# A change to a kernel

A Trainium2 kernel in raw Bass. Each change is traced through the code before it is run; then its result is given, and at the end why.

## The inputs

The reference program's inputs, by name, type and shape:

~~~text
L0_attn_hidden_states: float32 [4, 512, 128]
L0_attn_Wq: float32 [128, 128]
L0_attn_bq: float32 [128]
L0_attn_Wqa: float32 [128, 16]
L0_attn_bqa: float32 [16]
L0_attn_Wk: float32 [128, 128]
L0_attn_bk: float32 [128]
L0_attn_Wka: float32 [128, 16]
L0_attn_bka: float32 [16]
L0_attn_Wt: float32 [128, 128]
L0_attn_bt: float32 [128]
L0_ffn_w_gate: float32 [352, 128]
L0_ffn_w_up: float32 [352, 128]
L0_ffn_w_down: float32 [128, 352]
L0_c: float32 [4, 128]
L0_wmod: float32 [128, 768]
L1_attn_W_in: float32 [2, 512, 128]
L1_attn_conv_w: float32 [2, 256, 4]
L1_attn_conv_b: float32 [2, 256]
L1_attn_W_x: float32 [2, 40, 256]
L1_attn_W_dt: float32 [2, 256, 8]
L1_attn_b_dt: float32 [2, 256]
L1_attn_A_log: float32 [2, 256, 16]
L1_attn_D: float32 [2, 256]
L1_attn_W_out: float32 [2, 128, 256]
L1_ffn_router_w: float32 [8, 128]
L1_ffn_w1: float32 [8, 128, 512]
L1_ffn_b1: float32 [8, 512]
L1_ffn_w2: float32 [8, 512, 128]
L1_ffn_b2: float32 [8, 128]
L1_c: float32 [4, 128]
L1_wmod: float32 [128, 768]
~~~

## The kernel

This version passes the check below. Parts that the changes do not touch are left out, as marked.

~~~python
from contextlib import ExitStack
import numpy as np
import concourse.bass as bass
from concourse import mybir
ALU = mybir.AluOpType
ACT = mybir.ActivationFunctionType
AX = mybir.AxisListType.X
F32 = mybir.dt.float32
BF16 = mybir.dt.bfloat16
U32 = mybir.dt.uint32
P = 128
B, S, D = 4, 512, 128
TB = S // P
# ... lines 14 to 20 left out
FF = 352
# ... lines 22 to 24 left out
ROUND_LOW = 2.0 ** 22 + 1.0
# ... lines 26 to 32 left out
E = 8
# ... lines 34 to 51 left out
def after(engine, semaphore, value):
    if not isinstance(value, int) or value > 0:
        engine.wait_ge(semaphore, value)
class Chain:
    def __init__(self, engine, sem):
        self.engine, self.sem, self.count = engine, sem, 0
# ... lines 58 to 63 left out
    def link(self, ins):
        self.need(self.mark(ins))
def adaln_kernel(nc, x_in, vecs_in, bt_in, b2_in, w_mod_in, w_attn_in, w_ffn_in, w_in_in, w_x_in, w_dt_in,
                 w_out_in, w_router_in, b1_in, w1_in, w2_in, xm_rows, out):
    with ExitStack() as ctx:
# ... lines 69 to 72 left out
        ps = ctx.enter_context(nc.psum_tensor("ps", [P, 8, 512], F32))
        ident = sb("ident", [P, P])
# ... lines 75 to 79 left out
        w_attn = sb("w_attn", [P, 5, D])
        x_tok = sb("x_tok", [P, NT, D])
        xn = sb("xn", [P, NT, D])
        hT = sb("hT", [P, T])
        silu_c = sb("silu_c", [P, 2 * B])
        mod_cols = sb("mod_cols", [P, 6, B])
        gates = sb("gates", [P, 4, B, D])
        shift_b = sb("shift_b", [P, B, D])
        scale_b = sb("scale_b", [P, B, D])
        stats = sb("stats", [P, NT, 6])
        mv = sb("mv", [P, NT, 2])
        std = sb("std", [P, NT])
        rstd = sb("rstd", [P, NT])
        nmr = sb("nmr", [P, NT])
        tmpA = sb("tmpA", [P, 4096])
        tmpB = sb("tmpB", [P, 4096])
        mqT, mkT = tmpA[:, 0:T], tmpA[:, T:2 * T]
        soft = tmpB[:, 0:T].rearrange("p (b s) -> p b s", b=B)
        weighted = tmpB[:, T:T + 512]
        wk_pooled = tmpB[:, T + 512:T + 1024].rearrange("p (b d) -> p b d", b=B)
        wt_pooled = tmpB[:, T + 1024:T + 1536].rearrange("p (b d) -> p b d", b=B)
        bt_gate = sb("bt_gate", [P, B, D])
        sc4 = sb("sc4", [P, 16, B])
        NQW = 6 * D + FF
        w_ffn = sb("w_ffn", [P, NQW])
        q_mag = sb("q_mag", [P, NQW])
        q_amax = sb("q_amax", [P, NQW // QB])
        q_scale = sb("q_scale", [P, 3, NQW // QB])
        q_inv = sb("q_inv", [P, 3, NQW // QB])
        big = sb("big", [P, 2 * IC * T])
        wgT = big[:, 0:2 * FF].rearrange("p (i f) -> p i f", i=2)
        wdT = big[:, 2 * FF:2 * FF + 3 * D].rearrange("p (k d) -> p k d", k=3)
        wd_gated = big[:, 2048:2048 + 3 * B * D].rearrange("p (b k d) -> p b k d", b=B, k=3)
        x4 = big[:, 4096:4096 + 2 * TB * D].rearrange("p (k t d) -> p k t d", k=2, t=TB)
        xqT = big[:, 5120:5120 + 2 * S].rearrange("p (k s) -> p k s", k=2)
        mag_x = big[:, 6144:6144 + TB * D]
        mag_h = big[:, 6656:6656 + 4 * FF].rearrange("p (k f) -> p k f", k=2)
        silu_g = tmpA[:, 0:4 * FF].rearrange("p (h t f) -> p h t f", h=2, t=2)
# ... lines 118 to 123 stand in the diff
            return hid[:, pair % 2, :, :].rearrange("p t f -> p (t f)")
        w_in = sb("w_in", [P, L, 2 * DI])
        w_x = sb("w_x", [P, L, IC, DR + 2 * NS])
        w_dt = sb("w_dt", [DR, L, DI])
        w_out = sb("w_out", [P, L, IC, D])
        a_neg = sb("a_neg", [P, L, IC, NS])
        uT = tmpA[:].rearrange("p (b i s) -> p b i s", b=B, i=IC)
        zT = tmpB[:].rearrange("p (b i s) -> p b i s", b=B, i=IC)
        dtT = big[:, 0:IC * T].rearrange("p (b i s) -> p b i s", b=B, i=IC)
        dtuT = big[:, IC * T:2 * IC * T].rearrange("p (b i s) -> p b i s", b=B, i=IC)
        SP = S + KC - 1
        XD, DTP = [4, 5], [6, 6, 6, 0]
        hs_all = sb("hs_all", [P, 2 * IC * S])
        hs = hs_all[:].rearrange("p (k i s) -> p k i s", k=2, i=IC)
        hc_all = sb("hc_all", [P, 4 * IC * S])
        mod_rows = hc_all[0:B, 0:6 * D].rearrange("p (j d) -> p j d", j=6)
        row_abs = hc_all[0:B, 6 * D:10 * D].rearrange("p (j d) -> p j d", j=4)
        row_sign = hc_all[0:B, 10 * D:14 * D].rearrange("p (j d) -> p j d", j=4)
        bc_parts = sb("bc_parts", [96, B, S], BF16)
        bc_mid = hs_all[0:2 * NS, 0:S].bitcast(BF16).rearrange("p (k s) -> p k s", k=2)
        bc_rest = hs_all[0:2 * NS, S:3 * S].rearrange("p (k s) -> p k s", k=2)
        dt_low = hs_all[0:DR, 3 * S:4 * S]
        splus = dtuT
        da = sb("da", [P, 2, IC, S])
        u_pad = hc_all[:, 0:2 * IC * SP].rearrange("p (b i s) -> p b i s", b=2, i=IC)
        hc = hc_all[:].rearrange("p (k i s) -> p k i s", k=4, i=IC)
        row_sel = sb("row_sel", [96, 2 * NS], BF16)
        dbu = sb("dbu", [P, 2, IC, S])
        c_row = sb("c_row", [P, 4, S])
        conv = c_row[:].rearrange("p (b i) s -> p b i s", b=2)
        y_sb = sb("y_sb", [P, IC, S])
        h1T = xn[:].rearrange("p t d -> p (t d)")
        DT_AT = [4, 8, 12]
        LAG = 3
        SHARE = [3, 6, 9, 12, 15]
        NORMAL = [n for n in range(NS) if n not in SHARE]
        ROWS_AHEAD, INC_AHEAD, OUT_AT, Y_AT, SKIP_AT = 3, 3, 5, 2, 8
        DA_BUF = {n: i % 2 for i, n in enumerate(NORMAL)}
# ... lines 162 to 173 left out
        def since(buf, n):
            return next(d for d in range(1, NS + 1) if buf.get((n - d) % NS) == buf[n])
# ... lines 176 to 249 left out
        q_x, q_h = ({n: sem(f"{n}_{of}") for n in ("q_scale", "q_divided", "q_mag", "q_rounded", "q_done")}
                    for of in ("x", "h"))
        f_wtr, f_wT, f_wd, f_xn, f_h = (sem(n) for n in ("f_wtr", "f_wT", "f_wd", "f_xn", "f_h"))
        f_tr, f_xqT, f_gu, f_silu, f_hid = (sem(n) for n in ("f_tr", "f_xqT", "f_gu", "f_silu", "f_hid"))
        f_htr, f_hqT, f_down, f_x = (sem(n) for n in ("f_htr", "f_hqT", "f_down", "f_x"))
# ... lines 255 to 279 left out
        def _(sp):
# ... lines 281 to 290 left out
            for dst, src in ((w_in, w_in_in), (w_x, w_x_in), (w_dt, w_dt_in), (w_out, w_out_in)):
                sp.dma_start(dst[:], src).then_inc(ld_mamba, 16)
            sp.wait_ge(f_wtr, 1)
            for dst, src in ((w_router[:], w_router_in), (b1[:], b1_in), *((b2_be[b * E:(b + 1) * E, :], b2_in[0, :, :]) for b in range(B))):
                sp.dma_start(dst, src).then_inc(ld_mamba, 16)
# ... lines 296 to 314 left out
        def _(pool):
# ... lines 316 to 319 left out
            nc.gpsimd.affine_select(out=ident[:], in_=ones[:], compare_op=ALU.is_equal, fill=0.0, base=0,
# ... lines 321 to 330 left out
            def divide(q, k, buf, slot):
                n = buf.shape[1] // QB
                pool.wait_ge(q["q_scale"], k + 1)
                nc.gpsimd.tensor_tensor(blocks(buf), blocks(buf), q_inv[:, slot, 0:n].unsqueeze(2).to_broadcast([P, n, QB]),
                                        ALU.mult).then_inc(q["q_divided"], 1)
            def rescale(q, k, buf, mag, slot):
                n = buf.shape[1] // QB
                pool.wait_ge(q["q_rounded"], k + 1)
                nc.gpsimd.tensor_tensor(blocks(buf), blocks(mag), q_scale[:, slot, 0:n].unsqueeze(2).to_broadcast([P, n, QB]),
                                        ALU.mult).then_inc(q["q_done"], 1)
            def modulate_x(b):
                pool.wait_ge(f_xn, b + 1)
                chain.link(nc.gpsimd.tensor_tensor(x4[:, b % 2, :, :], x4[:, b % 2, :, :],
                                                   scale_b[:, b, :].unsqueeze(1).to_broadcast([P, TB, D]), ALU.mult))
                nc.gpsimd.tensor_tensor(x4[:, b % 2, :, :], x4[:, b % 2, :, :],
                                        shift_b[:, b, :].unsqueeze(1).to_broadcast([P, TB, D]), ALU.add).then_inc(f_h, 1)
            divide(q_x, 0, w_ffn[:], 0)
            rescale(q_x, 0, w_ffn[:], q_mag[:], 0)
# ... lines 349 to 352 left out
            for b in range(B):
                pool.wait_ge(xn_ready, TB * (b + 1))
                xb = x_tok[:, b * TB:(b + 1) * TB, :]
                nc.gpsimd.tensor_tensor(xb, xb, bt_gate[:, b, :].unsqueeze(1).to_broadcast([P, TB, D]),
                                        ALU.add).then_inc(x_bias, 1)
# ... lines 358 to 367 left out
            for pair in range(2 * B + 1):
# ... lines 369 to 371 left out
                if pair < 2 * B:
                    divide(q_h, pair, hid_flat(pair), 1 + pair % 2)
                if pair:
                    rescale(q_h, pair - 1, hid_flat(pair - 1), mag_h[:, (pair - 1) % 2, :], 1 + (pair - 1) % 2)
# ... lines 376 to 380 left out
            for k in range(L * IC):
                ins = nc.gpsimd.tensor_scalar(diag_d[:, k, :], ident[:], vec(V_DV + k), None, ALU.mult)
# ... lines 383 to 430 left out
            chain.link(nc.gpsimd.tensor_tensor(gate_rest, score, aux[:, :, :, 2], ALU.subtract))
            chain.link(nc.gpsimd.tensor_copy(aux[:, :, :, 3], gate_rest))
            nc.gpsimd.tensor_tensor(aux[:, :, :, 4], gate_rest, aux[:, :, :, 3], ALU.subtract).then_inc(e_aux, 1)
            pool.wait_ge(e_hi, B)
            nc.gpsimd.tensor_tensor(x_rest, x_mod[:], x_parts[:, 0, :, :], ALU.subtract).then_inc(e_rest, 1)
            pool.wait_ge(e_rest, 1)
            pool.wait_ge(e_mid, 1)
            nc.gpsimd.tensor_tensor(x_parts[:, 2, :, :], x_rest, x_parts[:, 1, :, :], ALU.subtract).then_inc(e_lo, 1)
# ... lines 439 to 442 left out
            for e in range(E):
                if e == E - 2:
# ... lines 445 to 448 left out
                    nc.gpsimd.indirect_dma_start(out, bass.IndirectOffsetOnAxis(last_dst, 0), yl_sum, None,
                                                 compute_op=ALU.add).then_inc(added_last, 16)
                pool.wait_ge(e_list, e + 1)
                for b in range(B):
# ... lines 453 to 456 left out
                    nc.gpsimd.indirect_dma_start(out, bass.IndirectOffsetOnAxis(slot_row[:, e, b:b + 1], 0), yg[:, e % 2, b, :],
                                                 None, compute_op=ALU.add).then_inc(added[b], 16)
        @block.scalar
        def _(act):
            act.wait_ge(ld_vec, 16)
            nc.scalar.activation(silu_c[:], vec(V_CT, 2 * B), ACT.Silu).then_inc(c_ready, 1)
# ... lines 463 to 465 left out
            def magnitudes(q, k, buf, mag):
                act.wait_ge(q["q_divided"], k + 1)
                nc.scalar.activation(mag, buf, ACT.Abs, scale=ROUND).then_inc(q["q_mag"], 1)
            def gate_rows(layer, rows, gate):
                act.wait_ge(mod_mm, 2 + layer)
                nc.scalar.copy(mod_rows[:, rows, :], ps[0:B, 7, 0:(4 - 2 * layer) * D].rearrange("p (j d) -> p j d", d=D))
# ... lines 472 to 489 left out
            gate_rows(0, slice(0, 4), slice(0, 4, 3))
            modulated(2)
            modulated(3)
            for b in range(B):
                act.wait_ge(a_mq, b + 1)
                nc.scalar.activation(mqT[:, b * S:(b + 1) * S], ps[:, 4 + b, :], ACT.Identity,
                                     bias=vec(V_BQ)).then_inc(a_mqT, 1)
            keys(0)
            keys(1)
            exps(0, 0, 2)
            keys(2)
            keys(3)
            exps(0, 1, 2)
            magnitudes(q_x, 0, w_ffn[:], q_mag[:])
            act.wait_ge(mod_bc, 1)
            nc.scalar.copy(gates[:, 0, :, :], ps[:, 0:B, 0:D]).then_inc(mod_done, 1)
            act.wait_ge(a_pooled, B)
            exps(1, 0, 9)
            nc.scalar.copy(shift_b[:], ps[:, 0:B, D:2 * D])
            nc.scalar.activation(scale_b[:], ps[:, 0:B, 2 * D:3 * D], ACT.Identity, bias=1.0)
            nc.scalar.copy(gates[:, 1, :, :], ps[:, 0:B, 3 * D:4 * D]).then_inc(mod_done, 1)
            exps(1, 1, 9)
            act.preload_act_table(ACT.Sqrt)
            act.wait_ge(f_wtr, 1)
            nc.scalar.copy(wgT, ps[:, 4:6, 0:FF]).then_inc(f_wT, 1)
            nc.scalar.copy(wdT[:, 0:2, :], ps[:, 6, 0:2 * P].rearrange("p (k d) -> p k d", k=2)).then_inc(f_wT, 1)
            nc.scalar.copy(wdT[0:KD[2], 2, :], ps[0:KD[2], 6, 2 * P:3 * P]).then_inc(f_wT, 1)
            def deviations(g):
                ts = slice(g * NT // 2, (g + 1) * NT // 2)
                act.wait_ge(stat_ready, NT + (g + 1) * NT // 2)
                nc.scalar.activation(std[:, ts], mv[:, ts, 1], ACT.Sqrt, bias=eps[:, 0:1]).then_inc(std_ready, 1)
            def normalise_x(b):
                act.wait_ge(nmr_ready, b // 2 + 1)
                after(act, f_tr, b - 1)
                for j in range(TB):
                    t = b * TB + j
                    ins = nc.scalar.activation(x4[:, b % 2, j, :], x_tok[:, t, :], ACT.Identity, bias=nmr[:, t:t + 1],
                                               scale=rstd[:, t:t + 1])
                ins.then_inc(f_xn, 1)
# ... lines 529 to 539 stand in the diff
            normalise_x(0)
            normalise_x(1)
            deviations(1)
            act.preload_act_table(ACT.Silu)
            gate_rows(1, slice(4, 6), slice(0, 2))
            magnitudes(q_x, 1, x_flat(0), mag_x)
            act.wait_ge(mod_bc, 2)
            nc.scalar.copy(gates[:, 2:4, :, :].rearrange("p g (h k) d -> p h k g d", h=2),
                           ps[:, 6:8, :].rearrange("p h (k g d) -> p h k g d", k=2, g=2)).then_inc(mod_done, 1)
            evacuate_x(0)
            for pair in range(2 * B):
# ... lines 551 to 566 stand in the diff
            evacuate_hidden(2 * B - 1)
            act.wait_ge(stat_ready, 3 * NT)
            nc.scalar.activation(std[:], mv[:, :, 1], ACT.Sqrt, bias=eps[:, 0:1]).then_inc(std_ready, 1)
            act.preload_act_table(ACT.Silu)
            act.wait_ge(mod_col, 2)
            for b in range(B):
                act.wait_ge(norm_tr, B + b + 1)
                nc.scalar.activation(hT[:, b * S:(b + 1) * S], ps[:, b, :], ACT.Identity, bias=mod_cols[:, 2, b:b + 1],
                                     scale=mod_cols[:, 3, b:b + 1]).then_inc(hT_ready, 1)
            for l in range(L):
                q = sems[l]
                def softplus_exp(b):
                    act.wait_ge(q["m_abs"], b + 1)
                    nc.scalar.activation(splus[:, b, :, :], splus[:, b, :, :], ACT.Exp, scale=-1.0).then_inc(q["m_ln"], 1)
                def softplus_ln(b):
                    act.wait_ge(q["m_ln"], 2 * b + 1)
                    nc.scalar.activation(splus[:, b, :, :], splus[:, b, :, :], ACT.Ln, bias=1.0).then_inc(q["m_ln"], 1)
                if l:
                    act.wait_ge(c_sum, NS * B)
                for b in range(B + 2):
                    if b >= 2:
                        k = b % 2
                        act.wait_ge(q["m_xd"], b - 1)
                        after(act, q["m_dtp"], b - 2)
                        nc.scalar.copy(dt_low, ps[2 * NS:2 * NS + DR, XD[k], :]).then_inc(q["m_dtl"], 1)
                        nc.scalar.copy(bc_parts[0:2 * NS, b - 2, :], ps[0:2 * NS, XD[k], :]).then_inc(q["m_hi"], 1)
                    if b == B + 1:
                        softplus_ln(0)
                    if b < B:
                        act.wait_ge(q["m_in"], 2 * b + 1)
                        act.wait_ge(pad_ready, l + 1)
                        after(act, q["m_conv"], IC * (b - 1))
                        nc.scalar.copy(u_pad[:, b % 2, :, KC - 1:SP], ps[:, 0:2, :]).then_inc(q["m_u0"], 1)
                        after(act, q["m_u"], IC * (b - 1))
                        for i in range(IC):
                            ins = nc.scalar.activation(conv[:, b % 2, i, :], ps[:, i, :], ACT.Identity,
                                                       scale=vec(V_CW + (l * IC + i) * KC + KC - 1))
                        ins.then_inc(q["m_u0"], 1)
                    if b >= 2:
                        act.wait_ge(q["m_r1"], b - 1)
                        after(act, q["m_lo"], b - 3)
                        nc.scalar.copy(bc_mid[:, k, :], bc_rest[:, k, :]).then_inc(q["m_mid"], 1)
                        nc.scalar.copy(bc_parts[2 * NS:4 * NS, b - 2, :], bc_rest[:, k, :]).then_inc(q["m_mid"], 1)
                    if 0 < b <= B:
                        for i in range(IC):
                            act.wait_ge(q["m_conv"], IC * (b - 1) + i + 1)
                            nc.scalar.activation(uT[:, b - 1, i, :], conv[:, (b - 1) % 2, i, :], ACT.Silu,
# ... lines 614 to 620 left out
                    if b < B:
                        act.wait_ge(q["m_in"], 2 * b + 2)
                        nc.scalar.activation(zT[:, b, :, :], ps[:, 2:4, :], ACT.Silu).then_inc(q["m_z"], 1)
# ... lines 624 to 631 left out
                def store_h(b):
                    act.wait_ge(c_out, l * B + b)
                    cols = slice((b - 1) * S, b * S) if isinstance(b, int) else bass.ds((b - 1) * S, S)
                    nc.scalar.copy(h1T[:, cols], ps[:, OUT, :]).then_inc(c_h, 1)
                for b in turns(act, B):
                    for n in range(NS):
# ... lines 638 to 643 left out
                        nc.scalar.copy(c_row[:, n % 4, :], ps[:, CB, :]).then_inc(c_cs, 1)
# ... lines 645 to 648 left out
                        if n + ROWS_AHEAD in SHARE:
# ... lines 650 to 652 left out
                            nc.scalar.copy(b_row[:, shares(m) % 2, :], ps[:, CB, :]).then_inc(c_bs, 1)
# ... lines 654 to 658 left out
                if l + 1 < L:
                    act.preload_act_table(ACT.Silu)
# ... lines 661 to 670 left out
            for b in range(B):
                act.wait_ge(e_xm, b + 1)
                bank = ps[:, b, :].rearrange("p (t d) -> p t d", t=TB)
                nc.scalar.copy(x_mod[:, b * TB:(b + 1) * TB, :], bank)
                nc.scalar.copy(x_parts[:, 0, b * TB:(b + 1) * TB, :], bank).then_inc(e_hi, 1)
            act.wait_ge(e_rest, 1)
            nc.scalar.copy(x_parts[:, 1, :, :], x_rest).then_inc(e_mid, 1)
            def inputs(e):
                act.wait_ge(e_gather, e + 1)
                after(act, e_h, HC * (e - 1))
                for g in range(2):
                    ins = nc.scalar.copy(xg[:, e % 2, COL[2 * g]:COL[2 * g] + 2 * P], ps[:, XG, 2 * g * P:2 * (g + 1) * P])
# ... lines 683 to 685 left out
            nc.scalar.copy(xl, ps[:, YY + 1, 0:BE].rearrange("p (b e) -> p e b", b=B)).then_inc(l_xl, 1)
# ... lines 687 to 703 left out
        def _(pe):
# ... lines 705 to 714 left out
            def transposes(b):
                pe.wait_ge(xn_ready, TB * (b + 1))
                for j in range(TB):
                    mm = nc.tensor.transpose(ps[:, b, j * P:(j + 1) * P], xn[:, b * TB + j, :], ident[:])
# ... lines 719 to 749 left out
                project(b, a_mk, w_attn[:, 2, :], hT[:, b * S:(b + 1) * S])
            query_scores(2)
            query_scores(3)
            for b in range(2, B):
                project(b, a_mk, w_attn[:, 2, :], hT[:, b * S:(b + 1) * S])
            pe.wait_ge(mod_row, 1)
            for b in range(B):
                pe.wait_ge(a_mkT, b + 1)
                mm = nc.tensor.matmul(ps[:, b, :], ident[0:B, b:b + 1].to_broadcast([B, P]),
                                      mod_rows[:, 0:4, :].rearrange("p j d -> p (j d)"), start=True, stop=True)
            mm.then_inc(mod_bc, 1)
            for b in range(B):
                pe.wait_ge(a_pooled, b + 1)
                pe.wait_ge(a_mkT, b + 1)
                pe.wait_ge(a_exp_s, b + 1)
                project(4 + b, a_score, wk_pooled[:, b, :], mkT[:, b * S:(b + 1) * S])
            attended(0)
            attended(1)
            pe.wait_ge(q_x["q_done"], 1)
            pe.wait_ge(a_exp_s, 2 * B)
            for i in range(2):
                for k, n in enumerate(KD):
                    nc.tensor.transpose(ps[:, 4 + i, k * P:k * P + n], w_ffn[0:n, (3 * i + k) * D:(3 * i + k + 1) * D],
                                        ident[0:n, 0:n])
            for k, n in enumerate(KD):
                mm = nc.tensor.transpose(ps[0:n, 6, k * P:(k + 1) * P], w_ffn[:, 6 * D + k * P:6 * D + k * P + n], ident[:])
            mm.then_inc(f_wtr, 1)
            attended(2)
            attended(3)
            pe.wait_ge(ld_mod[1], 16)
            modulation_rows(1, 0, slice(2 * D, 3 * D))
            modulation_rows(1, D, slice(5 * D, 6 * D))
            modulation_cols(1, [0, 1, 3, 4], 7, 2 * D).then_inc(mod_mm, 1)
            pe.wait_ge(mod_row, 2)
            pe.wait_ge(mod_col, 2)
            pe.wait_ge(f_wT, 3)
            for b in range(B):
                mm = nc.tensor.matmul(ps[:, 6 + b // 2, (b % 2) * 2 * D:(b % 2 + 1) * 2 * D], ident[0:B, b:b + 1].to_broadcast([B, P]),
                                      mod_rows[:, 4:6, :].rearrange("p j d -> p (j d)"), start=True, stop=True)
# ... lines 789 to 798 stand in the diff
                pe.wait_ge(f_xqT, b + 1)
                after(pe, f_silu, pair)
# ... lines 801 to 807 stand in the diff
                pe.wait_ge(q_h["q_done"], pair + 1)
# ... lines 809 to 839 stand in the diff
            for b in range(B):
                pe.wait_ge(xn_ready, NT + TB * (b + 1))
                pe.wait_ge(f_x, 2 * B)
                for j in range(TB):
                    mm = nc.tensor.transpose(ps[:, b, j * P:(j + 1) * P], xn[:, b * TB + j, :], ident[:])
                mm.then_inc(norm_tr, 1)
            pe.wait_ge(ld_mamba, 96 + 32 * B)
            pe.wait_ge(consts, 7)
            for l in range(L):
                q = sems[l]
                src = [hT, h1T][l]
                def project_in(b, half):
                    if l:
                        pe.wait_ge(c_h, b + 1)
                    elif b == 0:
                        pe.wait_ge(hT_ready, B + 2 * (half + 1))
                    after(pe, q[["m_u0", "m_z"][half]], [2, 1][half] * b)
                    for i in range(IC):
                        mm = nc.tensor.matmul(ps[:, 2 * half + i, :], w_in[:, l, (2 * half + i) * P:(2 * half + i + 1) * P],
                                              src[:, b * S:(b + 1) * S], start=True, stop=True)
                    mm.then_inc(q["m_in"], 1)
                project_in(0, 0)
                for b in range(B + 2):
                    if b >= 2:
                        pe.wait_ge(q["m_dtl"], b - 1)
                        if b < B + 1:
                            after(pe, q["m_abs"], b - 2)
                        for i in range(IC):
                            mm = nc.tensor.matmul(ps[:, DTP[b - 2] + i, :], w_dt[:, l, i * P:(i + 1) * P], dt_low,
                                                  start=True, stop=True)
                        mm.then_inc(q["m_dtp"], 1)
                    if b < B:
                        project_in(b, 1)
                    if b + 1 < B:
                        project_in(b + 1, 0)
                    if 0 < b <= B:
                        pe.wait_ge(q["m_u"], IC * b)
                        after(pe, q["m_r1"], b - 2)
                        after(pe, q["m_dtl"], b - 2)
# ... lines 879 to 887 left out
                def add_state(at, n):
                    pe.wait_ge(c_hc, at + 1)
                    for i in range(IC):
                        mm = nc.tensor.matmul(ps[:, YS + i, :], ident[:], hc[:, n % 4, i, :], start=(n == 0),
                                              stop=(n == NS - 1))
                    mm.then_inc(c_sum, 1)
                def project_out(b):
# ... lines 895 to 897 left out
                    if l:
                        cols = slice(b * S, (b + 1) * S) if isinstance(b, int) else bass.ds(b * S, S)
                        mm = nc.tensor.matmul(ps[:, OUT, :], ident[:], hT[:, cols], start=False, stop=True)
# ... lines 901 to 946 left out
            for b in range(B):
                for j in range(TB):
                    mm = nc.tensor.transpose(ps[:, b, j * P:(j + 1) * P], h1T[:, (b * TB + j) * P:(b * TB + j + 1) * P],
                                             ident[:])
                mm.then_inc(m_back, 1)
            for b in range(B):
                pe.wait_ge(xn_ready, 2 * NT + TB * (b + 1))
                pe.wait_ge(m_x, B)
                for j in range(TB):
                    mm = nc.tensor.transpose(ps[:, b, j * P:(j + 1) * P], xn[:, b * TB + j, :], ident[:])
# ... lines 957 to 963 left out
            for c in range(TB):
                mm = nc.tensor.transpose(ps[0:BE, 5, c * P:(c + 1) * P],
                                         s_perm[:, c, :, :].rearrange("p b e -> p (b e)"), ident[:])
            mm.then_inc(e_str, 1)
            pe.wait_ge(hT_ready, 3 * B)
            for b in range(B):
                for j in range(TB):
                    mm = nc.tensor.transpose(ps[:, b, j * P:(j + 1) * P], hT[:, (b * TB + j) * P:(b * TB + j + 1) * P], ident[:])
                mm.then_inc(e_xm, 1)
            pe.wait_ge(e_slot, 1)
            for c in range(TB):
                mm = nc.tensor.transpose(ps[:, YY, c * BE:(c + 1) * BE], slot_be[:, c * P:(c + 1) * P], ident[0:BE, 0:BE])
# ... lines 976 to 993 left out
            def last_lists():
                pe.wait_ge(ld_last, 16)
                nc.tensor.transpose(ps[:, YY + 1, 0:BE], xl_rows, ident[0:BE, 0:BE]).then_inc(l_tr, 1)
                nc.tensor.matmul(ps[0:BE, YY, LG_AT:LG_AT + BE], last_at[:, 1:2].to_broadcast([BE, BE]), ident[0:BE, 0:BE],
# ... lines 998 to 1016 left out
            def last_outputs(e):
                own = slice(YL_AT + e, YL_AT + e + (B - 1) * E + 1, E)
                for c in range(HC):
                    src = gelu_last[:, c, :] if e == E - 1 else gelu[:, e % 2, c, 2 * P:2 * P + B]
                    mm = nc.tensor.matmul(ps[:, LIST, own], w2[:, e, c, :], src, start=(c == 0), stop=(c == HC - 1))
                return mm
            def outputs(e):
# ... lines 1024 to 1032 left out
                for pair in range(2):
                    after(pe, e_yd, 2 * e + pair - 1)
                    for j in range(2):
# ... lines 1036 to 1038 left out
                        if e == E - 2 and pair == 0 and j == 0:
                            pe.wait_ge(e_yld, 1)
                            nc.tensor.transpose(ps[0:BE, LIST, YLT_AT:YLT_AT + D], yl_cols, ident[:]).then_inc(e_yl, 1)
                    mm.then_inc(e_y, 1)
                    if e == E - 2 and pair == 0:
                        pe.wait_ge(e_yld, 2)
                        nc.tensor.matmul(ps[0:BE, LIST, 0:D], last_same, yl[:], start=True, stop=True).then_inc(e_yl, 1)
            pe.wait_ge(e_lo, 1)
            pe.wait_ge(e_aux, 1)
            pe.wait_ge(e_slot_tr, 1)
            gather(0)
            last_lists()
            pe.wait_ge(ld_w, 16 * 4)
            for e in range(E):
                hidden(e)
                if e + 2 == E:
                    last_hidden()
                if e + 1 < E:
                    gather(e + 1)
                outputs(e)
        @block.vector
        def _(dve):
            v = nc.vector
            chain = Chain(dve, dve_chain)
            def layer_norm_stats(first=0, count=NT):
                for t in range(first, first + count):
                    m = chain.mark(v.bn_stats(stats[:, t, :], x_tok[:, t, :]))
                for t in range(first, first + count):
                    chain.need(m - first - count + 1 + t)
                    v.bn_aggr(mv[:, t, :], stats[:, t, :]).then_inc(stat_ready, 1)
            def normalise(turn):
                dve.wait_ge(std_ready, turn)
                chain.link(v.reciprocal(rstd[:], std[:]))
                for t in range(NT):
                    v.tensor_scalar(xn[:, t, :], x_tok[:, t, :], mv[:, t, 0:1], rstd[:, t:t + 1], ALU.subtract,
                                    ALU.mult).then_inc(xn_ready, 1)
            def scales(q, buf, slot):
                n = buf.shape[1] // QB
                chain.link(v.tensor_reduce(q_amax[:, 0:n], buf.rearrange("p (n q) -> p n q", q=QB), AX, ALU.max,
                                           apply_absolute_value=True))
# ... lines 1079 to 1084 stand in the diff
                chain.link(v.scalar_tensor_tensor(buf, mag, ROUND_LOW, buf, ALU.max, ALU.add))
                v.scalar_tensor_tensor(mag, mag, ROUND_LOW, buf, ALU.max, ALU.subtract).then_inc(q["q_rounded"], 1)
            v.memset(da[:, :, :, 0:1], 0.0).then_inc(decay_zero, 1)
            for k in range(2):
                dve.wait_ge(ld_x[k], 16)
                layer_norm_stats(k * NT // 2, NT // 2)
            dve.wait_ge(mod_mm, 1)
            v.tensor_copy(mod_cols[:, 0, :], ps[:, 4, 0:B])
            v.tensor_scalar(mod_cols[:, 1, :], ps[:, 4, B:2 * B], 1.0, None, ALU.add).then_inc(mod_col, 1)
            normalise(1)
            def gate_signs(layer, rows):
                dve.wait_ge(mod_raw, 1 + layer)
                mine = slice(2 * layer, 2 * layer + 2)
                chain.link(v.tensor_scalar(row_sign[:, mine, :], mod_rows[:, rows, :], 0.0, 0.5, ALU.is_ge, ALU.subtract))
                v.scalar_tensor_tensor(mod_rows[:, rows, :], row_abs[:, mine, :], 2 * GATE_MIN, row_sign[:, mine, :],
                                       ALU.max, ALU.mult).then_inc(mod_row, 1)
            dve.wait_ge(ld_vec, 16)
            v.tensor_scalar(sc4[:, 0, 0:2], vec(V_BQA, 2), SCALE, None, ALU.mult)
            dve.wait_ge(ld_ffn, 16)
            scales(q_x, w_ffn[:], 0)
            gate_signs(0, slice(0, 4, 3))
            def pool_max(k, g, at):
                mine = slice(2 * g, 2 * g + 2)
                for b in range(2 * g, 2 * g + 2):
                    dve.wait_ge(a_score, k * B + b + 1)
                    m = chain.mark(v.reduce_max(sc4[:, at, b:b + 1], ps[:, 4 + b, :], AX))
                chain.need(m)
                chain.link(v.tensor_scalar(sc4[:, at, mine], sc4[:, at, mine], SCALE, sc4[:, 0, k:k + 1],
                                           ALU.mult, ALU.add))
                v.tensor_scalar(sc4[:, at + 1, mine], sc4[:, at, mine], -1.0, sc4[:, 0, k:k + 1],
                                ALU.mult, ALU.add).then_inc(a_bias, 1)
            def pool_sum(k, g, src, at):
                mine = slice(2 * g, 2 * g + 2)
                for b in range(2 * g, 2 * g + 2):
                    dve.wait_ge(a_exp_s, k * B + b + 1)
                    m = chain.mark(v.tensor_tensor_reduce(weighted, soft[:, b, :], src[:, b * S:(b + 1) * S], 1.0, 0.0,
                                                          ALU.mult, ALU.add, sc4[:, at + 3, b:b + 1]))
                    chain.need(m)
# ... lines 1123 to 1125 left out
                pool_sum(0, g, mqT, 1)
                for b in range(2 * g, 2 * g + 2):
                    v.tensor_scalar(wk_pooled[:, b, :], w_attn[:, 3, :], sc4[:, 6, b:b + 1], None,
                                    ALU.mult).then_inc(a_pooled, 1)
            def value_weights(g):
                pool_sum(1, g, mkT, 8)
                mine = slice(2 * g, 2 * g + 2)
                chain.link(v.tensor_tensor(sc4[:, 14, mine], sc4[:, 13, mine], sc4[:, 6, mine], ALU.mult))
                dve.wait_ge(mod_done, 1)
                for b in range(2 * g, 2 * g + 2):
                    chain.link(v.scalar_tensor_tensor(wt_pooled[:, b, :], w_attn[:, 4, :], sc4[:, 14, b:b + 1], ident[:],
                                                      ALU.mult, ALU.add))
                    v.tensor_tensor(wt_pooled[:, b, :], wt_pooled[:, b, :], gates[:, 0, b, :], ALU.mult).then_inc(a_pooled, 1)
            pool_max(0, 0, 1)
            pool_max(0, 1, 1)
            key_weights(0)
            key_weights(1)
            round_fp4(q_x, 0, w_ffn[:], q_mag[:])
            pool_max(1, 0, 8)
            pool_max(1, 1, 8)
            value_weights(0)
            value_weights(1)
            for b in range(B):
                dve.wait_ge(a_out, b + 1)
                dve.wait_ge(x_bias, b + 1)
                xb = x_tok[:, b * TB:(b + 1) * TB, :].rearrange("p t d -> p (t d)")
                v.tensor_tensor(xb, xb, ps[:, b, :], ALU.add).then_inc(a_x, 1)
                dve.wait_ge(a_x, b + 1)
                layer_norm_stats(b * TB, TB)
                if b % 2:
                    ts = slice((b - 1) * TB, (b + 1) * TB)
                    dve.wait_ge(std_ready, 2 + b // 2)
                    chain.link(v.reciprocal(rstd[:, ts], std[:, ts]))
                    v.scalar_tensor_tensor(nmr[:, ts], mv[:, ts, 0], -1.0, rstd[:, ts], ALU.mult, ALU.mult).then_inc(nmr_ready, 1)
            def scales_x(b):
                dve.wait_ge(f_h, b + 1)
                dve.wait_ge(q_x["q_done"], b + 1)
                scales(q_x, x_flat(b), 0)
# ... lines 1164 to 1170 stand in the diff
            own = mod_cols[:, 2:6, :].rearrange("p (j k) b -> p j k b", k=2)
            v.tensor_copy(own[:, :, 0, :], cols[:, :, 0, :])
            v.tensor_scalar(own[:, :, 1, :], cols[:, :, 1, :], 1.0, None, ALU.add).then_inc(mod_col, 1)
            gate_signs(1, slice(4, 6))
            round_fp4(q_x, 1, x_flat(0), mag_x)
            scales_x(1)
            for pair in range(2 * B):
# ... lines 1178 to 1184 stand in the diff
                scales(q_h, hid_flat(pair), 1 + pair % 2)
# ... lines 1186 to 1197 stand in the diff
            layer_norm_stats()
            dve.wait_ge(mod_done, 3)
            normalise(4)
            for l in range(L):
                q = sems[l]
                def softplus(b):
                    dve.wait_ge(q["m_ln"], 2 * b + 2)
                    dve.wait_ge(q["m_pos"], IC * (b + 1))
                    v.tensor_tensor(dtT[:, b, :, :], dtT[:, b, :, :], splus[:, b, :, :], ALU.add).then_inc(q["m_dt"], 1)
                if l:
                    dve.wait_ge(c_scan, B * NS)
                v.memset(u_pad[:, :, :, 0:KC - 1], 0.0).then_inc(pad_ready, 1)
                for b in range(B + 2):
                    if b >= 2:
                        k = b % 2
                        dve.wait_ge(q["m_hi"], b - 1)
                        after(dve, q["m_mid"], 2 * (b - 3))
                        after(dve, q["m_lo"], b - 3)
                        v.tensor_tensor(bc_rest[:, k, :], ps[0:2 * NS, XD[k], :], bc_parts[0:2 * NS, b - 2, :],
                                        ALU.subtract).then_inc(q["m_r1"], 1)
                        if b == B + 1:
                            if l == 0:
                                dve.wait_ge(a_exp, 1)
                                v.tensor_scalar(a_neg[:], a_neg[:], -1.0, None, ALU.mult).then_inc(a_ready, 1)
                            softplus(0)
                        dve.wait_ge(q["m_dtp"], b - 1)
                        for i in range(IC):
                            v.tensor_scalar(dtT[:, b - 2, i, :], ps[:, DTP[b - 2] + i, :], vec(V_BDT + l * IC + i), 0.0,
                                            ALU.add, ALU.max).then_inc(q["m_pos"], 1)
                    if b < B:
                        dve.wait_ge(q["m_u0"], 2 * b + 2)
                        marks = [0] * IC
                        for tap in range(KC - 1):
                            for i in range(IC):
                                if tap:
                                    chain.need(marks[i])
                                ins = v.scalar_tensor_tensor(conv[:, b % 2, i, :], u_pad[:, b % 2, i, tap:tap + S],
                                                             vec(V_CW + (l * IC + i) * KC + tap), conv[:, b % 2, i, :],
                                                             ALU.mult, ALU.add)
# ... lines 1237 to 1240 left out
                    if b >= 2:
                        dve.wait_ge(q["m_mid"], 2 * (b - 1))
                        v.tensor_tensor(bc_parts[4 * NS:6 * NS, b - 2, :], bc_rest[:, k, :], bc_mid[:, k, :],
                                        ALU.subtract).then_inc(q["m_lo"], 1)
# ... lines 1245 to 1248 left out
                for b in turns(dve, B):
                    for n in range(NS):
# ... lines 1251 to 1271 left out
                        v.tensor_tensor_scan(hs3[HS_BUF[n]], decay, step, 0.0, ALU.mult, ALU.add).then_inc(c_scan, 1)
# ... lines 1273 to 1275 left out
            for b in range(B):
# ... lines 1277 to 1282 left out
                v.tensor_tensor(xb, xb, gated, ALU.add).then_inc(m_x, 1)
# ... lines 1284 to 1289 left out
            v.tensor_tensor(s_tok, flat, s_red[:, 0, :].unsqueeze(2).to_broadcast([P, NT, E]),
                            ALU.subtract).then_inc(e_sh, 1)
# ... lines 1292 to 1304 left out
            chain.link(v.tensor_tensor_scan(slot_be, ones[0:BE, 0:1].to_broadcast([BE, S]), chosen, 0.0, ALU.mult, ALU.add))
# ... lines 1306 to 1310 left out
            chain.link(v.tensor_tensor(last_at[:, 1:2], last_at[:, 0:1], first_row[:], ALU.add))
# ... lines 1312 to 1332 left out
            def last_targets():
                chain.link(v.tensor_tensor(last_lower, last_same, lower, ALU.mult))
                chain.link(v.reduce_max(last_to[:, 0:1], last_lower, AX))
                chain.link(v.tensor_tensor(last_to[:, 1:2], spare_row, last_at[:, 1:2], ALU.subtract))
                chain.link(v.scalar_tensor_tensor(last_to[:, 2:3], last_to[:, 1:2], last_to[:, 0:1], last_at[:, 1:2],
                                                  ALU.mult, ALU.add))
# ... lines 1339 to 1342 left out
            def last_gated():
                dve.wait_ge(e_yl, 2)
                chain.link(v.tensor_tensor(yl[:], ps[0:BE, LIST, YLT_AT:YLT_AT + D], b2_be[:], ALU.add))
# ... lines 1346 to 1349 left out
            def slot_sums(e, pair):
                dve.wait_ge(e_y, 2 * e + pair + 1)
                after(dve, e_yg, B * (e - 1) + 2 * pair + 2)
                v.tensor_tensor(yb[:, pair, :, :], ps[:, YY + pair, 0:2 * D].rearrange("p (j d) -> p j d", j=2),
                                b2[:, e, :].unsqueeze(1).to_broadcast([P, 2, D]), ALU.add).then_inc(e_yd, 1)
# ... lines 1355 to 1384 left out
def _layout(x):
# ... lines 1386 to 1394 left out
    pad = lambda w: np.concatenate([w, np.zeros((3 * P - FF, D), w.dtype)]).reshape(3, P, D).transpose(1, 0, 2)
# ... lines 1396 to 1427 left out
~~~

## The check

Each version is built for the chip and then run in the instruction-level simulator with its race detector on. The run must end, and the outputs must be finite and agree with the reference within bounds. A version can fail by a data race, a semaphore race, a deadlock, NaN or inf, wrong values, a read of memory that it has not written, or a refusal by the build. The simulator fills memory that was never written with NaN and refuses most reads of bytes that still belong to an earlier tile.

## Change 1, to the kernel above

~~~diff
--- before.py
+++ after.py
@@ -118,6 +118,7 @@
         hid = tmpB[:, 0:4 * FF].rearrange("p (h t f) -> p h t f", h=2, t=2)
         hqT = tmpB[:, 4 * FF:4 * FF + 12 * P].rearrange("p (h t k n) -> p h t k n", h=2, t=2, k=3)
         KD = [P, P, FF - 2 * P]
+        GATE, UP, HIDT, MAG = 0, 2, 4, 6
         def x_flat(b):
             return x4[:, b % 2, :, :].rearrange("p t d -> p (t d)")
         def hid_flat(pair):
@@ -529,11 +530,11 @@
             def evacuate_x(b):
                 act.wait_ge(f_tr, b + 1)
                 after(act, f_gu, 2 * (b - 1))
-                nc.scalar.copy(xqT[:, b % 2, :], ps[:, 0, :]).then_inc(f_xqT, 1)
+                nc.scalar.copy(xqT[:, b % 2, :], ps[:, GATE, :]).then_inc(f_xqT, 1)
             def evacuate_hidden(pair):
                 act.wait_ge(f_htr, pair + 1)
                 after(act, f_down, pair - 1)
-                src = ps[:, 5:7, 0:3 * P].rearrange("p t (k n) -> p t k n", k=3)
+                src = ps[:, HIDT:HIDT + 2, 0:3 * P].rearrange("p t (k n) -> p t k n", k=3)
                 nc.scalar.copy(hqT[:, pair % 2, :, 0:2, :], src[:, :, 0:2, :])
                 nc.scalar.copy(hqT[0:KD[2], pair % 2, :, 2, :], src[0:KD[2], :, 2, :]).then_inc(f_hqT, 1)
             deviations(0)
@@ -551,16 +552,16 @@
                 b = pair // 2
                 act.wait_ge(f_gu, pair + 1)
                 after(act, f_hid, pair - 1)
-                nc.scalar.activation(silu_g[:, pair % 2, :, :], ps[:, 1:3, 0:FF], ACT.Silu).then_inc(f_silu, 1)
+                nc.scalar.activation(silu_g[:, pair % 2, :, :], ps[:, GATE:GATE + 2, 0:FF], ACT.Silu).then_inc(f_silu, 1)
+                if pair % 2 and b + 1 < B:
+                    evacuate_x(b + 1)
                 if pair >= 2:
                     evacuate_hidden(pair - 2)
-                if pair % 2 and b + 1 < B:
-                    evacuate_x(b + 1)
                 if pair % 2 == 0 and b + 1 < B:
                     act.wait_ge(q_x["q_done"], b + 2)
                     magnitudes(q_x, b + 2, x_flat(b + 1), mag_x)
-                after(act, q_h["q_done"], pair - 1)
-                magnitudes(q_h, pair, hid_flat(pair), mag_h[:, pair % 2, :])
+                after(act, q_h["q_rounded"], pair)
+                magnitudes(q_h, pair, hid[:, pair % 2, :, :], ps[:, MAG:MAG + 2, 0:FF])
                 if pair % 2 and b + 2 < B:
                     normalise_x(b + 2)
             evacuate_hidden(2 * B - 2)
@@ -789,10 +790,10 @@
             mm.then_inc(mod_bc, 1)
             def transpose_x(b):
                 pe.wait_ge(q_x["q_done"], b + 2)
-                after(pe, f_xqT, b)
+                after(pe, f_silu, 2 * b)
                 after(pe, a_x, B if b == 0 else 0)
                 for j in range(TB):
-                    mm = nc.tensor.transpose(ps[:, 0, j * P:(j + 1) * P], x4[:, b % 2, j, :], ident[:])
+                    mm = nc.tensor.transpose(ps[:, GATE, j * P:(j + 1) * P], x4[:, b % 2, j, :], ident[:])
                 mm.then_inc(f_tr, 1)
             def gate_and_up(pair):
                 b, h = divmod(pair, 2)
@@ -801,7 +802,7 @@
                 after(pe, f_hid, pair)
                 for i in range(2):
                     for j in range(2):
-                        mm = nc.tensor.matmul(ps[:, 1 + 2 * i + j, 0:FF], xqT[:, b % 2, (2 * h + j) * P:(2 * h + j + 1) * P],
+                        mm = nc.tensor.matmul(ps[:, GATE + 2 * i + j, 0:FF], xqT[:, b % 2, (2 * h + j) * P:(2 * h + j + 1) * P],
                                               wgT[:, i, :], start=True, stop=True)
                 mm.then_inc(f_gu, 1)
             def transpose_hidden(pair):
@@ -809,31 +810,31 @@
                 if pair == 0:
                     pe.wait_ge(mod_done, 3)
                 after(pe, f_hqT, pair)
+                after(pe, f_x, pair - 1)
                 for j in range(2):
                     for k, n in enumerate(KD):
-                        mm = nc.tensor.transpose(ps[0:n, 5 + j, k * P:(k + 1) * P], hid[:, pair % 2, j, k * P:k * P + n],
+                        mm = nc.tensor.transpose(ps[0:n, HIDT + j, k * P:(k + 1) * P], hid[:, pair % 2, j, k * P:k * P + n],
                                                  ident[:])
                 mm.then_inc(f_htr, 1)
             def down(pair):
                 pe.wait_ge(f_hqT, pair + 1)
                 pe.wait_ge(f_wd, B)
-                after(pe, f_x, pair)
                 for j in range(2):
                     for k, n in enumerate(KD):
-                        mm = nc.tensor.matmul(ps[:, 7, j * P:(j + 1) * P], hqT[0:n, pair % 2, j, k, :],
+                        mm = nc.tensor.matmul(ps[:, HIDT + j, 3 * P:4 * P], hqT[0:n, pair % 2, j, k, :],
                                               wd_gated[0:n, pair // 2, k, :], start=(k == 0), stop=(k == 2))
                 mm.then_inc(f_down, 1)
             transpose_x(0)
             gate_and_up(0)
             for pair in range(2 * B):
+                if pair % 2 and pair // 2 + 1 < B:
+                    transpose_x(pair // 2 + 1)
                 if pair + 1 < 2 * B:
                     gate_and_up(pair + 1)
                 if pair >= 2:
                     down(pair - 2)
                 if pair:
                     transpose_hidden(pair - 1)
-                if pair % 2 == 0 and pair // 2 + 1 < B:
-                    transpose_x(pair // 2 + 1)
             down(2 * B - 2)
             transpose_hidden(2 * B - 1)
             down(2 * B - 1)
@@ -1079,6 +1080,13 @@
                 chain.link(v.tensor_scalar(q_scale[:, slot, 0:n], q_amax[:, 0:n], 1.0 / QMAX, 1e-12, ALU.mult, ALU.max))
                 chain.link(v.reciprocal(q_inv[:, slot, 0:n], q_scale[:, slot, 0:n]))
                 v.tensor_scalar(q_inv[:, slot, 0:n], q_inv[:, slot, 0:n], TIE_DOWN, None, ALU.mult).then_inc(q["q_scale"], 1)
+            def round_hidden(pair):
+                dve.wait_ge(q_h["q_divided"], pair + 1)
+                dve.wait_ge(q_h["q_mag"], pair + 1)
+                buf, mag = hid[:, pair % 2, :, :], ps[:, MAG:MAG + 2, 0:FF]
+                rounded = mag_h[:, pair % 2, :].rearrange("p (t f) -> p t f", t=2)
+                chain.link(v.scalar_tensor_tensor(buf, mag, ROUND_LOW, buf, ALU.max, ALU.add))
+                v.scalar_tensor_tensor(rounded, mag, ROUND_LOW, buf, ALU.max, ALU.subtract).then_inc(q_h["q_rounded"], 1)
             def round_fp4(q, k, buf, mag):
                 dve.wait_ge(q["q_divided"], k + 1)
                 dve.wait_ge(q["q_mag"], k + 1)
@@ -1164,7 +1172,7 @@
             def add_down(pair):
                 dve.wait_ge(f_down, pair + 1)
                 xh = x_tok[:, 2 * pair:2 * pair + 2, :]
-                v.tensor_tensor(xh, xh, ps[:, 7, 0:2 * P].rearrange("p (t d) -> p t d", t=2), ALU.add).then_inc(f_x, 1)
+                v.tensor_tensor(xh, xh, ps[:, HIDT:HIDT + 2, 3 * P:4 * P], ALU.add).then_inc(f_x, 1)
             scales_x(0)
             dve.wait_ge(mod_raw, 2)
             cols = ps[:, 7, 2 * D:2 * D + 4 * B].rearrange("p (j k b) -> p j k b", j=2, k=2)
@@ -1178,7 +1186,7 @@
                 b = pair // 2
                 dve.wait_ge(f_silu, pair + 1)
                 after(dve, f_htr, pair - 1)
-                v.tensor_tensor(hid[:, pair % 2, :, :], silu_g[:, pair % 2, :, :], ps[:, 3:5, 0:FF],
+                v.tensor_tensor(hid[:, pair % 2, :, :], silu_g[:, pair % 2, :, :], ps[:, UP:UP + 2, 0:FF],
                                 ALU.mult).then_inc(f_hid, 1)
                 dve.wait_ge(f_hid, pair + 1)
                 after(dve, q_h["q_done"], pair - 1)
@@ -1186,12 +1194,12 @@
                 if pair % 2 == 0 and 0 < b < B - 1:
                     scales_x(b + 1)
                 if pair:
-                    round_fp4(q_h, pair - 1, hid_flat(pair - 1), mag_h[:, (pair - 1) % 2, :])
+                    round_hidden(pair - 1)
+                if pair >= 2:
+                    add_down(pair - 2)
                 if pair % 2 == 0 and b + 1 < B:
                     round_fp4(q_x, b + 2, x_flat(b + 1), mag_x)
-                if pair >= 2:
-                    add_down(pair - 2)
-            round_fp4(q_h, 2 * B - 1, hid_flat(2 * B - 1), mag_h[:, 1, :])
+            round_hidden(2 * B - 1)
             add_down(2 * B - 2)
             add_down(2 * B - 1)
             dve.wait_ge(f_x, 2 * B)
~~~

### Trace

1. The diff, hunk by hunk.
   - New constants: GATE=0, UP=2, HIDT=4, MAG=6 (PSUM banks).
   - `evacuate_x` reads bank 0 under its new name. `evacuate_hidden` reads banks 4-5 instead of 5-6.
   - ACT loop: silu reads banks 0-1, `evacuate_x` moves before `evacuate_hidden`, and the hidden magnitudes go to PSUM banks 6-7 behind `q_rounded` instead of `q_done`.
   - PE `transpose_x` waits on `f_silu` at 2b instead of `f_xqT`. `gate_and_up` writes banks 0-3.
   - PE `transpose_hidden` writes banks 4-5, columns 0:384, with a new wait `after(pe, f_x, pair - 1)`. `down` writes banks 4-5, columns 384:512, and loses `after(pe, f_x, pair)`. `transpose_x` moves to odd pairs, ahead of `gate_and_up`.
   - DVE gets `round_hidden`. `add_down` reads banks 4-5, columns 384:512. The product reads UP. `add_down` now precedes the x rounding.

2. Bank 0 is now shared by x transposes and gate. `transpose_x(1)` at pair 1 follows `gate_and_up(1)`, whose gate half ACT reads in silu(1). `after(pe, f_silu, 2 * b)` asks for f_silu >= 2, so silu(1) is done. `gate_and_up(2)` then overwrites bank 0, and `pe.wait_ge(f_xqT, b + 1)` asks for 2, so `evacuate_x(1)` has read it. At b=3 the values are f_silu >= 6 and f_xqT >= 4, the same fit. For b=0 the old contents of banks 0-3 belong to attention, and a_x >= B covers their reader. These edges are sound.

3. UP banks 2-3: `gate_and_up(pair)` waits f_hid >= pair, and f_hid counts the products that read UP. Pair 3 needs products 0 to 2. Closed.

4. MAG banks 6-7: who used them before? The broadcast for mod_bc turn 2 fills them, and ACT copies them out itself before the loop. DVE reads `cols` in bank 7 before signalling mod_col 2, which PE awaits before that broadcast. The first magnitudes write is behind both: for ACT's own copy, `evacuate_x(0)` raises `f_xqT` after it, `gate_and_up(0)` awaits that, and ACT awaits the `f_gu` it raises. Reuse: magnitudes(pair) needs q_rounded >= pair, so `round_hidden(pair-1)` has read the single buffer. Operands are legal: ACT writes 4-byte PSUM elements, and each `scalar_tensor_tensor` has one PSUM tensor input (`mag`) beside an SBUF one. The Trainium skill's PSUM page allows one PSUM tensor input per VectorE instruction.

5. `mag_h` is now written by DVE. `round_hidden(pair-1)` in trip `pair` overwrites the half last read by rescale(pair-3), needing q_done >= pair-2; the DVE trip has already waited `q_done` at pair-1. The final `round_hidden(7)` needs q_done >= 6, and trip 7 waited 6. Closed. Its two inputs are ready by q_divided and q_mag.

6. Does the reordering deadlock? Trip 1: ACT `evacuate_x(1)` needs f_tr 2, from PE `transpose_x(1)`, which needs q_x done 3. That comes from the DVE x rounding in trip 0. Trip 3: f_tr 3 needs the x rounding of DVE trip 2, after `add_down(0)`, which needs f_down 1, from `down(0)` in PE trip 2, which needs f_hqT 1 from ACT trip 2. None of these printed edges leads back. Some Pool loop lines are left out, but the printed divide and rescale lines make no cycle.

7. Banks 4-5 hold two things. Is `transpose_hidden` kept off `add_down`'s read? PE trip p issues `down(p-2)` and then `transpose_hidden(p-1)`. For p=2, `down(0)` writes banks 4-5, columns 384:512. `transpose_hidden(1)` then waits q_done 2, f_hqT 1, and `after(pe, f_x, 0)`, which emits nothing. DVE trip 2 runs `round_hidden(1)` and then `add_down(0)`, which waits f_down 1. q_done 2 follows `round_hidden(1)`, which precedes `add_down(0)`, so it says nothing about that read. PE may write columns 0:384 of banks 4-5 while DVE reads columns 384:512 of the same banks and partitions. The Trainium skill's PSUM page says a TensorE write and a VectorE read in one bank and quadrant collide even at disjoint columns, without arbitration.

8. Middle trip p=4: `transpose_hidden(3)` waits f_x >= 2, which covers `add_down(0)` and `add_down(1)`. `down(2)` has just been issued, and its reader `add_down(2)` would be the third f_x increment. The wait is one short. Last trips: `transpose_hidden(7)` waits f_x >= 6, while `add_down(6)` would be the seventh. The pattern holds on every trip from 2 on.

9. `down` lost its own f_x wait; is the same-byte overwrite still ordered? `down(2)` in trip 4 follows `gate_and_up(5)`, which waits f_hid >= 5, the product of DVE trip 4, issued after `add_down(1)` in trip 3. That orders the overwrite. In trip 7 no `gate_and_up` is issued, so `down(5)` has only f_hqT 6, and the last f_x wait before it is `transpose_hidden(5)`: f_x >= 4. The reader `add_down(4)` gives the fifth. The f_hqT 6 path runs through `transpose_hidden(5)`, q_done 6 and `round_hidden(5)`, which stands before `add_down(4)` in DVE trip 6. `gate_and_up(7)` asks f_hid 7, the product at the head of that trip, also earlier. So columns 384:512 may be rewritten with nothing ordering the read. `down(6)` against `add_down(5)` is the same: f_x >= 5 where 6 is needed. `down(7)` likewise has 6 where 7 is needed.

10. Do ACT's reads of banks 4-5 meet `down`? `down(p-2)` waits f_hqT p-1, so `evacuate_hidden(p-2)` is over, and the next evacuation waits f_htr from a transpose issued after that `down`; PE completes matmuls in order. Closed.

11. Weighing: renaming, MAG buffer, bank 0 sharing and the wait graph hold. The shared HIDT banks do not. The bank conflict between `transpose_hidden(1)` and `add_down(0)` is met first, and the unordered same-byte overwrite by `down(5)` of what `add_down(4)` reads is independent of how bank conflicts are judged. In time the reads may often finish early, but no semaphore orders them. The forecast is a race report.

Verdict before the run: it fails with a data race (chance of passing: 8 in 100).

### Result

The version failed with a data race.

~~~text
PsumBankConflict: PSUM bank conflict (core 0): PE WRITE(ps) and the earlier DVE READ(ps) both use PSUM bank 4, partitions 0-31, and nothing orders them: the earlier instruction is DVE instruction #195 and engine PE is only synchronized with DVE instructions through #194.
Prior Instruction I-4633 : DVE TensorTensor wait:S[f_down]>=1 out=[dt.float32@x_tok_set:[[2048, 128], [1, 256]]] in=[dt.float32@x_tok_set:[[2048, 128], [1, 256]], dt.float32@ps_set+2432:[[4096, 128], [512, 2], [1, 128]]] op=AluOpType.add  update:S[f_x]++1
Current Instruction I-2342 :  PE Matmult wait:S[f_hqT]>=1 out=[dt.float32@ps_set+2048:[[4096, 128], [1, 128]]] in=[dt.float32@ident_set:[[128, 128], [1, 128]], dt.float32@tmpB_set+704:[[4096, 128], [1, 128]]] start_tensor_calc=True stop_tensor_calc=True is_transpose=True tile_size=(128, 128) tile_position=(0, 0) 
~~~

## Trying a fix

Steps 7 to 9 found this: PE I-2342 is `transpose_hidden(1)` in bank 4, and DVE #195, I-4633, is `add_down(0)`, beyond the known #194. `after(pe, f_x, pair - 1)` is one short; this repair makes it count `add_down(pair - 1)`. Waiting there also orders the later `down(pair)`.

~~~diff
--- before.py
+++ after.py
@@ -811,5 +811,5 @@
                     pe.wait_ge(mod_done, 3)
                 after(pe, f_hqT, pair)
-                after(pe, f_x, pair - 1)
+                after(pe, f_x, pair)
                 for j in range(2):
                     for k, n in enumerate(KD):
~~~

`transpose_hidden(pair)` now follows `add_down(pair - 1)`, and `down(pair)` comes behind that transpose, so the tail overwrites are ordered too. The new edge should not deadlock: `add_down(pair - 1)` needs `down(pair - 1)`, issued just before, and `round_hidden(pair)`, whose inputs need no transpose of that pair. The final call waits for 7 of 8 increments. The remaining risk is a hidden conflict in banks 0-3 or 6-7, or in left-out Pool lines. Chance of passing: 88 in 100.

The patched version passed the check.

The run confirms that `f_x` at `pair` clears the reported conflict, builds and ends without deadlock; the patched version was not run on a chip. It cures the fault. It gives up the overlap of a pair's transposes with the previous pair's `add_down`, which is the overlap at fault. The same-byte overwrites by `down(5)` to `down(7)` never showed in a run of their own; their closure rests on the count. The shared banks stay.

## Why change 1 failed

The deciding rule is in both the message and the Trainium skill's PSUM page: two engines on one bank and quadrant must be ordered, even at disjoint columns. A chip is exposed too. By that page an overlap raises `PSUM_COLLISION` and mostly gives the reader wrong data. Whether they would overlap in time was not run.

Before the change, `down` used bank 7, apart from the transposes, behind its own `after(pe, f_x, pair)`.

The trace in hindsight. Step 7 decided it, and it predicted the very pair in the message. Step 8's "one short" recounts correctly.

Step 9's second fault, `down(5)` over what `add_down(4)` reads, was not reached by the failing run but holds in the code. The patched version does not have it: `transpose_hidden(5)`, `(6)` and `(7)` then wait `f_x` 5, 6 and 7 ahead of `down(5)`, `down(6)` and `down(7)`.

Step 6 leaned partly on left-out Pool lines. The patched version's run settles its deadlock doubt, and supports the closures in steps 2 to 5 and 10 as far as the check goes.

To carry over. When a change moves one matmul's output into free columns of a bank that another matmul writes, check that a wait orders each writer against every read or write that another engine makes in the same bank and quadrant, not only against the reader of its own columns. Include the first trip, where `after` may emit nothing.
